# A change to a kernel

A Trainium2 kernel in raw Bass. Each change is traced through the code before it is run; then its result is given, and at the end why.

## The inputs

From the reference program:

~~~python
kernel_name = 'mk_xattn_ffn_d2_seqx_r8_d925c9'
~~~

The reference program's inputs, by name, type and shape:

~~~text
x: float32 [4, 512, 128]
ctx_1024: float32 [4, 77, 128]
L0_xattn_conv_w: float32 [4, 128, 128]
L0_xattn_conv_b: float32 [128]
L0_ffn_routing_W: float32 [8, 128]
L0_ffn_expert_bias: float32 [8]
L0_ffn_sW1: float32 [128, 64]
L0_ffn_sb1: float32 [64]
L0_ffn_sW2: float32 [64, 128]
L0_ffn_sb2: float32 [128]
L0_ffn_rW1: float32 [8, 128, 64]
L0_ffn_rb1: float32 [8, 64]
L0_ffn_rW2: float32 [8, 64, 128]
L0_ffn_rb2: float32 [8, 128]
L1_xattn_Wq: float32 [128, 128]
L1_xattn_bq: float32 [128]
L1_xattn_Wk: float32 [128, 128]
L1_xattn_bk: float32 [128]
L1_xattn_Wv: float32 [128, 128]
L1_xattn_bv: float32 [128]
L1_xattn_Wo: float32 [128, 128]
L1_xattn_bo: float32 [128]
L1_ffn_W_exp: float32 [128, 512]
L1_ffn_b_exp: float32 [512]
L1_ffn_up_weights: float32 [9, 256, 2, 2]
L1_ffn_up_bias: float32 [512]
L1_ffn_down_weights: float32 [9, 256, 2, 2]
L1_ffn_W_con: float32 [512, 128]
L1_ffn_b_con: float32 [128]
L1_ffn_down_bias: float32 [128]
~~~

## The kernel

This version passes the check below. Parts that the changes do not touch are left out, as marked.

~~~python
from contextlib import ExitStack
import concourse.bass as bass
from concourse import mybir
F32 = mybir.dt.float32
F32R = mybir.dt.float32r
BF16 = mybir.dt.bfloat16
ALU = mybir.AluOpType
ACT = mybir.ActivationFunctionType
AX = mybir.AxisListType
P = 128
EPS = 1e-5
def two_layer_block(nc, inp, out):
    x, ctx_in = inp["x"], inp["ctx_1024"]
    B, S, D = x.shape
    C = ctx_in.shape[1]
    NT = S // P
    RATE = inp["L0_xattn_conv_w"].shape[0]
    HALF = S // 2
    TC = (C - RATE) // RATE + 1
    E, HE = inp["L0_ffn_rb1"].shape
    NJ = E * HE // P
    HID = inp["L1_ffn_W_exp"].shape[1]
    NH = HID // P
    HEADS = 16
    HD = D // HEADS
    NG = D // 32
    HG = HEADS // NG
    SCALE = float(HD) ** -0.5
    NB = 3
    CUT1 = HALF - TC - P
    CUT3 = S - C - 3 * P
    CW = 96
    ctx = ExitStack()
    with ctx:
        def sb(name, shape, dt=F32):
            return ctx.enter_context(nc.sbuf_tensor(name, shape, dt))
        def sem(name):
            return ctx.enter_context(nc.semaphore(name))
        X = sb("X", [P, B, NT, D])
        XS = sb("XS", [P, B, NT, D])
# ... lines 41 to 43 left out
        convw = sb("convw", [P, RATE, D])
        comp = sb("comp", [P, B, D])
        convb = sb("convb", [1, D])
        convm = sb("convm", [1, P])
# ... lines 48 to 70 left out
        rows = sb("rows", [32, P])
        cols = sb("cols", [P, 32])
        w1 = sb("w1", [P, E * HE + HE])
        w2 = sb("w2", [P, NJ + 1, D])
# ... lines 75 to 94 left out
        wq = sb("wq", [P, D])
        wk = sb("wk", [P, D])
        wv = sb("wv", [P, D])
        wo = sb("wo", [P, D])
# ... lines 99 to 102 left out
        cx = sb("cx", [C, B, D])
        cxT = sb("cxT", [P, B * C])
        kf = sb("kf", [P, B * C])
        kh = sb("kh", [P, B * C], F32R)
        kl = sb("kl", [P, B * C], F32R)
        KR = sb("KR", [96, NG, B * C], F32R)
        hm = sb("hm", [96, HG])
        ones_p = sb("ones_p", [P, HG, C])
        KS = sb("KS", [P, NG, B, HG, C], F32R)
        VA = sb("VA", [C, B, HEADS, 32])
# ... lines 113 to 115 left out
        QS = sb("QS", [P, 2, NG, S], F32R)
# ... lines 117 to 119 left out
        RING = NJ
        expw = sil[0:C, 0:RING, :]
        US = sb("US", [P, 2, NG, S])
# ... lines 123 to 126 left out
        BW = sb("BW", [P, 3, 12, 2, 2])
        M = sb("M", [P, 2, 3, 8, 8])
        pa = sb("pa", [P, 2, 3, 32])
        pb = sb("pb", [P, 2, 3, 32])
        Mo = sb("Mo", [P, 3, 8, 8])
        MR = sb("MR", [P, 3, 2, NH, 8])
        mk0 = sb("mk0", [P, 16])
        mk1 = sb("mk1", [P, 2, 8])
        mk2 = sb("mk2", [P, 64])
        G0 = sb("G0", [P, 2, NH, P])
        G1 = sb("G1", [P, 2, NH, P])
        G2 = g[:, :, 0:NH, :].rearrange("p u t (v k) -> p u t v k", k=P)
        U = sb("U", [P, 2, NH, D + 2])
        V = sb("V", [P, 2, NH, D])
        wuh = sb("wuh", [P, HID], F32R)
        wul = mT[:, 0, :]
        nh, nl = qh, ql
        bup = sb("bup", [P, NH])
        bank = [ctx.enter_context(nc.psum_tensor(f"bank{i}", [P, S], F32)) for i in range(8)]
        bw_dram = nc.dram_tensor("bw_dram", (2, 4, 24, 32), F32, kind="Internal").ap()
        mid_dram = nc.dram_tensor("mid_dram", (8, P, 8), F32, kind="Internal").ap()
        mh_dram = nc.dram_tensor("mh_dram", (3, 2, HID, 8), F32, kind="Internal").ap()
        names = """ld_xc ld_conv ld_rows ld_w1 ld_w2 ld_bc ld_cx ld_wa ld_wk ld_wv ld_wexp ld_wcon bw_sorted ld_bw
        rows_z ident_ready consts_ready masks_ready cols_ps cols_ready pool_step dve_step act_step
        conv_ve conv_rstd conv_nrm conv_tp conv_T conv_ps s0_ve s0_ready xs_ready x1_done
        ve_ready rstd_ready ln_nrm tp_ps nT_ready logits_ps lg_ready compared ln_ready sp_ready
        beats_ready rank_ready a_ready cnat_z comb_ready combT_ps cT_ready combT_ready hid_ps silu_done gate_ps gated y_ps x2_done
        cxT_ps cxT_ready k_ps kf_ready k_split KR_ready KS_ready KS_ones v_ps VA_z VA_ready
        q_ps qf_ready q_split a_ps max_done mx_z mx_ready mT_ps mT_ready
        s_ps exp_done pv_done us_ready ut_ps an_ready anT_ps aT_ready o_ps bo_added x3_done
        ones_ready M_ready mid_stored M_sorted MR_ready G_ready wexpT_ps bf_ps bf_ready wup_ps wuh_ready wul_ready nl_ready bup_ready
        hid1_ps hid1_kept gelu_done y1_ps bfin_sum bfin_added x4_done stored""".split()
        s = {n: sem(n) for n in names}
        ld_x = [sem("ld_x_first"), sem("ld_x_rest")]
        ld_xs = [sem("ld_xs_first"), sem("ld_xs_rest")]
        ld_Q = [[sem(f"ld_Q{u}{q}") for q in range(NG)] for u in range(2)]
        ld_M = [sem(f"ld_M{u}") for u in range(2)]
        block = ctx.enter_context(nc.Block())
        R_RB1, R_SB1, R_BQ, R_BK, R_BE, R_UB, R_RW = 0, 4, 5, 6, 7, 11, 15
        NR = R_RW + E
        A_SLOTS = (1, 1, 2, 2, 3, 3, 4, 4, 5, 6, 6, 7, 7, 8, 9, 9)
        MT_SLOT = 10
        UT_SLOTS = (5, 6, 8, 9)
        EXP_SLOTS = (11, 12, 13, 14)
        GATE_BANKS = (4, 5, 2, 3)
        def T_SLOT(b):
            return 4 if b < 0 else 1
        def Q_SLOT(b):
            return 6 if b < 0 else 3
        def BF_SLOTS(b):
            return (1, 3, 12) if b < 0 else (11, 13, 15)
        def T_BANK(k):
            return 0 if k < 2 * B else 2 if k < 2 * B + 2 else 4 + k % 2
        def A_BANK(k):
            return 2 + k % (4 if k < NT * NG else 2)
        def BF_BANK(k, part):
            return ((6, 7, 6) if k == 0 else (2, 3, 2))[part]
        @block.sync
        def _(sp_):
            dma = sp_.dma_start
            def load_shifted(b0, b1):
                bs = slice(b0, b1)
                for t in range(2):
                    dma(XS[:, bs, t, :], x[bs, TC + P * t:TC + P * t + P, :].rearrange("b p d -> p b d")).then_inc(ld_xs[b0 > 0], 16)
                dma(XS[:, bs, 2, :], x[bs, HALF + C:HALF + C + P, :].rearrange("b p d -> p b d")).then_inc(ld_xs[b0 > 0], 16)
                dma(XS[0:CUT3, bs, 3, :], x[bs, HALF + C + P:S, :].rearrange("b p d -> p b d")).then_inc(ld_xs[b0 > 0], 16)
                dma(XS[CUT3:P, bs, 3, :], ctx_in[bs, :, :].rearrange("b p d -> p b d")).then_inc(ld_xs[b0 > 0], 16)
            def load_stream(b0, b1):
                dma(X[:, b0:b1, :, :].rearrange("p b t d -> p (b t) d"),
                    x[b0:b1].rearrange("b (t p) d -> p (b t) d", p=P)).then_inc(ld_x[b0 > 0], 16)
            def row(name):
                return inp[name].rearrange("(a d) -> a d", a=1)
# ... lines 199 to 208 left out
            for r, src in ((R_RW, inp["L0_ffn_routing_W"]), (R_RB1, inp["L0_ffn_rb1"].rearrange("(j e) h -> j (e h)", j=NJ)),
                           (R_BQ, row("L1_xattn_bq")), (R_BK, row("L1_xattn_bk")),
                           (R_BE, inp["L1_ffn_b_exp"].rearrange("(a d) -> a d", d=P)),
                           (R_UB, inp["L1_ffn_up_bias"].rearrange("(a d) -> a d", d=P))):
# ... lines 213 to 216 left out
            dma(w1[:, E * HE:], inp["L0_ffn_sW1"]).then_inc(s["ld_w1"], 16)
            dma(wk[:, :], inp["L1_xattn_Wk"]).then_inc(s["ld_wk"], 16)
            load_stream(1, B)
            dma(wv[:, :], inp["L1_xattn_Wv"]).then_inc(s["ld_wv"], 16)
# ... lines 221 to 225 left out
            W = [inp["L1_ffn_up_weights"], inp["L1_ffn_down_weights"]]
# ... lines 227 to 263 left out
            def stack_q(b, gq):
                u = b % 2
                sp_.wait_ge(s["q_split"], b + 1)
                if b >= 2:
                    sp_.wait_ge(s["exp_done"], HEADS * (b - 2) + HG * (gq + 1))
                r = slice(32 * gq, 32 * gq + 32)
                for at, src in ((0, qh), (32, qh), (64, ql)):
                    dma(QS[at:at + 32, u, gq, :].bitcast(F32), src[r, u, :].bitcast(F32)).then_inc(ld_Q[u][gq], 16)
            def stack_max(b):
                u = b % 2
                sp_.wait_ge(s["mT_ready"], b + 1)
                if b >= 2:
                    sp_.wait_ge(s["exp_done"], HEADS * (b - 1))
                for gq in range(NG):
                    dma(QS[96:128, u, gq, :].bitcast(F32), mT[32 * gq:32 * gq + 32, u, :].bitcast(F32)).then_inc(ld_M[u], 16)
# ... lines 279 to 294 left out
        def _(pool):
            gp = nc.gpsimd
            n = [0]
            def step(ins):
                n[0] += 1
                ins.then_inc(s["pool_step"], 1)
                pool.wait_ge(s["pool_step"], n[0])
            gp.memset(rows[:, :], 0.0).then_inc(s["rows_z"], 1)
            step(gp.memset(ident[:, :], 0.0))
# ... lines 304 to 319 left out
            def shift_scales(b):
                pool.wait_ge(s["s0_ve"], b + 1)
                gp.tensor_tensor(smean[:, b, :], smv[:, b, :, 0], nkeep[:, :], ALU.mult)
                step(gp.tensor_tensor(srs[:, b, :], sve[:, b, :], mhalf[:, :], ALU.pow))
                gp.tensor_tensor(sbias[:, b, :], smean[:, b, :], srs[:, b, :], ALU.mult)
                step(gp.tensor_tensor(sscale[:, b, :], srs[:, b, :], keep[:, :], ALU.mult))
                gp.tensor_tensor(sscale[:, b, :], sscale[:, b, :], raw[:, :], ALU.add).then_inc(s["s0_ready"], 1)
            def rstd_of(k):
                pool.wait_ge(s["ve_ready"], k + 1)
                gp.tensor_tensor(rstd[:, k % 2, :], ve[:, k % 2, :], mhalf[:, :], ALU.pow).then_inc(s["rstd_ready"], 1)
            def count_beaten(b):
                pool.wait_ge(s["compared"], b + 1)
                step(gp.tensor_tensor(ties[:, :, :, :].rearrange("p t e f -> p t (e f)"),
                                      ties[:, :, :, :].rearrange("p t e f -> p t (e f)"),
                                      tri[:, :, :].rearrange("p e f -> p (e f)").unsqueeze(1).broadcast_to((P, NT, E * E)), ALU.mult))
                gp.tensor_tensor(beats[:, :, :, :].rearrange("p t e f -> p (t e f)"),
                                 beats[:, :, :, :].rearrange("p t e f -> p (t e f)"),
                                 ties[:, :, :, :].rearrange("p t e f -> p (t e f)"), ALU.add).then_inc(s["beats_ready"], 1)
            def roots_of(b):
                pool.wait_ge(s["sp_ready"], b + 1)
                gp.tensor_tensor(roots[:, :, :], top[:, :, 0:2], phalf[:, :, :], ALU.pow).then_inc(s["a_ready"], 1)
            pool.wait_ge(s["conv_ve"], 1)
            gp.tensor_tensor(crs[:, :], cve[:, :], mhalf[0:B * TC, :], ALU.pow).then_inc(s["conv_rstd"], 1)
            shift_scales(0)
            step(gp.memset(tri[:, :, :], 1.0))
# ... lines 345 to 356 left out
            step(gp.tensor_copy(M[:, 0, 2, :, :], M[:, 0, 0, :, :]))
            pool.wait_ge(s["rstd_ready"], 1)
            step(gp.memset(ones_p[96:128, :, :], 0.0))
            for at in (0, HG):
# ... lines 361 to 364 left out
            last.then_inc(s["ones_ready"], 1)
            pool.wait_ge(s["ones_ready"], 1)
            shift_scales(2)
            def block_stage(m):
                if m == 0:
                    pool.wait_ge(s["ld_bw"], 16 * 6)
                lo = 2 ** m
                hi = 4 // lo
                src, dst = m % 2, 1 - m % 2
                for d in range(3):
                    Mi = M[:, src, d, :, :].rearrange("p i (h c l) -> p i h c l", c=2, l=lo)
                    Wm = BW[:, d, m::3, :, :] if d == 1 else BW[:, d, 4 * m:4 * m + 4, :, :]
                    for r in range(2):
                        for c, t_ in ((0, pa), (1, pb)):
                            w_ = Wm[:, :, r, c].rearrange("p (h l) -> p h l", l=lo).unsqueeze(1).broadcast_to((P, 8, hi, lo))
                            o_ = t_[:, r, d, :].rearrange("p (i h l) -> p i h l", i=8, l=lo)
                            last = gp.tensor_tensor(o_, Mi[:, :, :, c, :], w_, ALU.mult)
                step(last)
                for d in range(3):
                    Mn = M[:, dst, d, :, :].rearrange("p i (h c l) -> p i h c l", c=2, l=lo)
                    for r in range(2):
                        a_ = pa[:, r, d, :].rearrange("p (i h l) -> p i h l", i=8, l=lo)
                        b_ = pb[:, r, d, :].rearrange("p (i h l) -> p i h l", i=8, l=lo)
                        last = gp.tensor_tensor(Mn[:, :, :, r, :], a_, b_, ALU.add)
                step(last)
            def blocks_out():
                step(gp.tensor_copy(Mo[0:64, :, :, :].rearrange("p d i j -> p (d i j)"), M[0:64, 1, :, :, :].rearrange("p d i j -> p (d i j)")))
                for d in range(3):
                    last = gp.tensor_copy(Mo[64:128, d, :, :], M[64:128, 1, d, :, :].rearrange("p i j -> p j i"))
                last.then_inc(s["M_ready"], 1)
                pool.wait_ge(s["M_ready"], 1)
            def head_keys(gqs):
                pool.wait_ge(s["KR_ready"], 16 * 3 * NG)
                pool.wait_ge(s["masks_ready"], 1)
                for gq in gqs:
                    for b in range(B):
                        gp.tensor_tensor(KS[0:96, gq, b, :, :],
                                         KR[:, gq, C * b:C * b + C].bitcast(F32).unsqueeze(1).broadcast_to((96, HG, C)),
                                         hm[:, :].unsqueeze(2).broadcast_to((96, HG, C)), ALU.mult).then_inc(s["KS_ready"], 1)
            def digit_matrix(u, d):
                for t in range(NH):
                    if d == 0:
                        last = gp.tensor_tensor(G0[:, u, t, :].rearrange("p (k j) -> p k j", j=8),
                                                MR[:, 0, u, t, :].unsqueeze(1).broadcast_to((P, 16, 8)),
                                                mk0[:, :].unsqueeze(2).broadcast_to((P, 16, 8)), ALU.mult)
                    elif d == 1:
                        for b6 in range(2):
                            last = gp.tensor_tensor(G1[:, u, t, 64 * b6:64 * b6 + 64].rearrange("p (j k) -> p j k", k=8),
                                                    MR[:, 1, u, t, :].unsqueeze(2).broadcast_to((P, 8, 8)),
                                                    mk1[:, b6, :].unsqueeze(1).broadcast_to((P, 8, 8)), ALU.mult)
                    else:
                        last = gp.tensor_tensor(G2[:, u, t, :, :].rearrange("p v (c k) -> p (v c) k", k=64),
                                                MR[:, 2, u, t, :].unsqueeze(2).broadcast_to((P, 8, 64)),
                                                mk2[:, :].unsqueeze(1).broadcast_to((P, 8, 64)), ALU.mult)
                last.then_inc(s["G_ready"], 1)
            def add_row(b, k, row_, done):
                pool.wait_ge(s["ln_nrm"], k)
                gp.tensor_tensor(X[:, b, :, :], X[:, b, :, :], row_[:, :].unsqueeze(1).broadcast_to((P, NT, D)),
                                 ALU.add).then_inc(s[done], 1)
            for b in range(B):
                count_beaten(b)
                roots_of(b)
                rstd_of(b + 1)
                if b == 0:
                    shift_scales(3)
                if b == 1:
                    block_stage(0)
                    block_stage(1)
                if b == 2:
                    block_stage(2)
                    blocks_out()
                    head_keys((0,))
                    gp.memset(mx[:, :, :, :].bitcast(F32), 0.0).then_inc(s["mx_z"], 1)
            head_keys((1, 2, 3))
            pool.wait_ge(s["MR_ready"], 16 * 3)
            digit_matrix(0, 0)
            rstd_of(B + 1)
            pool.wait_ge(s["y_ps"], B)
            digit_matrix(1, 2)
            digit_matrix(0, 1)
            digit_matrix(1, 1)
            pool.wait_ge(s["ld_bc"], 48)
            add_row(0, B + 1, bob, "bo_added")
            digit_matrix(0, 2)
            digit_matrix(1, 0)
            add_row(1, B + 2, bob, "bo_added")
            gp.tensor_tensor(bfin[:, :], bfin[:, :], bfin2[:, :], ALU.add).then_inc(s["bfin_sum"], 1)
            for b in range(2, B):
                rstd_of(B + b)
                add_row(b, B + b + 1, bob, "bo_added")
            pool.wait_ge(s["bfin_sum"], 1)
            for b in range(B):
                rstd_of(2 * B + b)
                add_row(b, 2 * B + b + 1, bfin, "bfin_added")
        @block.scalar
        def _(act_):
            sc = nc.scalar
            n = [0]
            def step(ins):
                n[0] += 1
                ins.then_inc(s["act_step"], 1)
                act_.wait_ge(s["act_step"], n[0])
            def copy_nT(k):
                act_.wait_ge(s["tp_ps"], k + 1)
                to = nT if k < 2 * B else nh
                sc.copy(to[:, k % 2, :], bank[T_BANK(k)][:, :]).then_inc(s["nT_ready"], 1)
            def copy_q(b):
                act_.wait_ge(s["q_ps"], b + 1)
                if b >= 1:
                    act_.wait_ge(s["q_split"], b)
                sc.activation(qf[:, :], bank[min(b, 1)][:, :], ACT.Identity, bias=cols[:, R_BQ:R_BQ + 1]).then_inc(s["qf_ready"], 1)
            def shift_rows(b):
                act_.wait_ge(s["s0_ready"], b + 1)
                for t in range(NT):
                    last = sc.activation(XS[:, b, t, :], XS[:, b, t, :], ACT.Identity, scale=sscale[:, b, t:t + 1], bias=sbias[:, b, t:t + 1])
                last.then_inc(s["xs_ready"], 1)
            sc.preload_act_table_set("natural_log_exp_and_others")
            act_.wait_ge(s["conv_tp"], 1)
            act_.wait_ge(s["consts_ready"], 1)
            sc.copy(cpad[:, :, :, CUT1:P].rearrange("p b r j -> p r b j"),
                    bank[5][:, 0:RATE * B * TC].rearrange("p (r b j) -> p r b j", r=RATE, b=B)).then_inc(s["conv_T"], 1)
            shift_rows(0)
            act_.wait_ge(s["cxT_ps"], 1)
            sc.copy(cxT[:, :], bank[5][:, 0:B * C]).then_inc(s["cxT_ready"], 1)
            shift_rows(1)
            act_.wait_ge(s["cols_ps"], 1)
            sc.copy(cols[:, 0:NR], bank[7][:, 0:NR]).then_inc(s["cols_ready"], 1)
            copy_nT(0)
            for b in range(B):
                if b:
                    sc.preload_act_table_set("natural_log_exp_and_others")
                act_.wait_ge(s["lg_ready"], b + 1)
                step(sc.activation(el[:, :, :], nlg[:, :, :], ACT.Exp))
                sc.activation(rt[:, :, :], el[:, :, :], ACT.Ln, bias=1.0).then_inc(s["ln_ready"], 1)
                for j in range(NJ + 1):
                    if b == 0 and j == NJ:
                        act_.wait_ge(s["k_ps"], 1)
                        sc.activation(kf[:, :], bank[7][:, 0:B * C], ACT.Identity, bias=cols[:, R_BK:R_BK + 1]).then_inc(s["kf_ready"], 1)
                    if b and j == NJ:
                        copy_nT(b + 1)
                    act_.wait_ge(s["hid_ps"], (NJ + 1) * b + j + 1)
                    hb = bank[2 + ((NJ + 1) * b + j) % 2]
                    if j < NJ:
                        if b >= 1:
                            act_.wait_ge(s["gated"], NJ * (2 * b - 1) + j + 1)
                        sc.activation(sil[:, j, :], hb[:, :], ACT.Silu,
                                      bias=cols[:, R_RB1 + j:R_RB1 + j + 1]).then_inc(s["silu_done"], 1)
                    else:
                        if b >= 2:
                            act_.wait_ge(s["y_ps"], b - 1)
                        sc.activation(g[0:HE, b % 2, NJ, :], hb[0:HE, :], ACT.Silu,
                                      bias=cols[0:HE, R_SB1:R_SB1 + 1]).then_inc(s["silu_done"], 1)
                act_.wait_ge(s["combT_ps"], b + 1)
                sc.copy(cT24[:, :], bank[6][0:NB * E, 0:S // 2].bitcast(BF16)).then_inc(s["cT_ready"], 1)
                sc.copy(g[HE:HE + E + 1, b % 2, NJ, :], bank[1][HE:HE + E + 1, :]).then_inc(s["combT_ready"], 1)
                if b == 0:
                    copy_nT(b + 1)
                if b + 2 < B:
                    shift_rows(b + 2)
                if b >= 2:
                    if b == B - 1:
                        copy_q(0)
                    act_.wait_ge(s["ones_ready"], 1)
                    for gq in (2 * b - 4, 2 * b - 3):
                        last = sc.copy(KS[96:128, gq, :, :, :].rearrange("p b i c -> p b (i c)"),
                                       ones_p[96:128, :, :].rearrange("p i c -> p (i c)").unsqueeze(1).broadcast_to((32, B, HG * C)))
                    last.then_inc(s["KS_ones"], 1)
            act_.wait_ge(s["wexpT_ps"], 1)
            sc.copy(U[:, 0, :, 0:D], bank[7][:, :].rearrange("p (t d) -> p t d", t=NH))
            sc.copy(U[:, 0, :, D:D + 2], cols[:, R_BE:R_BE + NH].unsqueeze(2).broadcast_to((P, NH, 2))).then_inc(s["bf_ready"], 1)
            def copy_butterfly(c):
                k, part = divmod(c, 3)
                act_.wait_ge(s["bf_ps"], c + 1)
                if part < 2:
                    sc.copy(U[:, (k + 1) % 2, 2 * part:2 * part + 2, :],
                            bank[BF_BANK(k, part)][:, 0:2 * (D + 2)].rearrange("p (t d) -> p t d", t=2)).then_inc(s["bf_ready"], 1)
                else:
                    sc.copy(V[:, (k + 1) % 2, :, :], bank[BF_BANK(k, part)][:, :].rearrange("p (t d) -> p t d", t=NH)).then_inc(s["bf_ready"], 1)
            def weights_of(h):
                act_.wait_ge(s["s_ps"], h + 1)
                if h >= RING:
                    act_.wait_ge(s["pv_done"], h - RING + 1)
                sc.activation(expw[:, h % RING, :], bank[4 + h % 2][0:C, :], ACT.Exp, scale=SCALE).then_inc(s["exp_done"], 1)
            def copy_values(q):
                act_.wait_ge(s["pv_done"], HG * (q + 1))
                if q >= 2 * NG:
                    act_.wait_ge(s["ut_ps"], NT * (q // NG - 1))
                sc.copy(US[:, q // NG % 2, q % NG, :], bank[6 + q % 2][:, :]).then_inc(s["us_ready"], 1)
            for b in range(-1, B):
                for i in range(HEADS):
# ... lines 555 to 559 left out
                    if i == T_SLOT(b) and b + 2 < B:
                        copy_nT(B + b + 2)
                    if i == Q_SLOT(b) and b + 2 < B:
                        copy_q(b + 2)
                    if i == MT_SLOT and b + 1 < B:
                        act_.wait_ge(s["mT_ps"], b + 2)
                        if b >= 1:
                            act_.wait_ge(ld_M[(b + 1) % 2], 16 * NG * ((b + 1) // 2))
                        sc.copy(mT[:, (b + 1) % 2, :], bank[0][:, :]).then_inc(s["mT_ready"], 1)
                    if b <= 1 and i in BF_SLOTS(b):
                        copy_butterfly(3 * (b + 1) + BF_SLOTS(b).index(i))
                    if b == 2 and i == MT_SLOT + 1:
                        act_.wait_ge(s["wup_ps"], 1)
                        sc.copy(wuh[:, :], bank[2][:, :]).then_inc(s["wuh_ready"], 1)
                    if i == 8 and b == B - 1:
                        copy_nT(2 * B)
                    if i == 15 and b >= 1:
                        act_.wait_ge(s["anT_ps"], b)
                        sc.copy(aT[:, (b - 1) % 2, :], bank[0][:, :]).then_inc(s["aT_ready"], 1)
            copy_values(NG * B - 1)
            def gelu(k):
                b, j = divmod(k, NH)
                if b:
                    act_.wait_ge(s["hid1_ps"], k + 1)
                else:
                    act_.wait_ge(s["hid1_kept"], k + 1)
                if k == 0:
                    act_.wait_ge(s["bup_ready"], 1)
                if b >= 2:
                    act_.wait_ge(s["y1_ps"], b - 1)
                src = bank[2 + k % 2] if b else g[:, 0, j, :]
                sc.activation(g[:, b % 2, j, :], src[:, :], ACT.Gelu, bias=bup[:, j:j + 1]).then_inc(s["gelu_done"], 1)
            copy_nT(2 * B + 1)
            for j in range(NH):
                gelu(j)
            act_.wait_ge(s["anT_ps"], B)
            sc.copy(aT[:, (B - 1) % 2, :], bank[0][:, :]).then_inc(s["aT_ready"], 1)
            for b in range(1, B):
                for j in range(NH):
                    if j == 2 and b + 1 < B:
                        copy_nT(2 * B + b + 1)
                    gelu(NH * b + j)
        @block.vector
        def _(dve):
            v = nc.vector
            n = [0]
            def step(ins):
                n[0] += 1
                ins.then_inc(s["dve_step"], 1)
                dve.wait_ge(s["dve_step"], n[0])
            def moments(src, st, mv_, ve_, ready):
                for t in range(NT):
                    last = v.bn_stats(st[:, t, :], src(t))
                step(last)
                for t in range(NT):
                    last = v.bn_aggr(mv_[:, t, :], st[:, t, :])
                step(last)
                v.tensor_scalar(ve_, mv_[:, :, 1], EPS, None, ALU.add).then_inc(s[ready], 1)
            def shift_moments(b):
                dve.wait_ge(ld_xs[b > 0], 80)
                moments(lambda t: XS[:, b, t, :], stat[:, :, :], smv[:, b, :, :], sve[:, b, :], "s0_ve")
            def shift_add(b):
                dve.wait_ge(s["xs_ready"], b + 1)
                dve.wait_ge(ld_x[b > 0], 16)
                step(v.tensor_tensor(X[:, b, :, :], X[:, b, :, :], XS[:, b, :, :], ALU.add))
                if b == 0:
                    dve.wait_ge(s["conv_ps"], 1)
                    v.tensor_tensor(X[:, 0, 1, :], X[:, 0, 1, :], bank[4][:, 0:D], ALU.add).then_inc(s["x1_done"], 1)
                else:
                    v.tensor_tensor(X[:, b, 1, :], X[:, b, 1, :], comp[:, b, :], ALU.add).then_inc(s["x1_done"], 1)
                dve.wait_ge(s["x1_done"], b + 1)
            def stream_moments(b, k):
                moments(lambda t: X[:, b, t, :], stat[:, :, :], mv[:, k % 2, :, :], ve[:, k % 2, :], "ve_ready")
            def scale_rows(b, k):
                u = k % 2
                dve.wait_ge(s["rstd_ready"], k + 1)
                if k >= 2:
                    dve.wait_ge(s["tp_ps"], k - 1)
                for t in range(NT):
                    last = v.tensor_scalar(nrm[:, u, t, :], X[:, b, t, :], mv[:, u, t, 0:1], rstd[:, u, t:t + 1], ALU.subtract, ALU.mult)
                last.then_inc(s["ln_nrm"], 1)
            def normalise(b, k):
                stream_moments(b, k)
                scale_rows(b, k)
            def logits(b):
                dve.wait_ge(s["logits_ps"], b + 1)
                if b == 0:
                    dve.wait_ge(s["ld_rows"], 16 * 8)
                else:
                    dve.wait_ge(s["beats_ready"], b)
                step(v.tensor_tensor(lg[:, :, :], bank[0][:, 0:NT * E].rearrange("p (t e) -> p t e", e=E),
                                     ebias[:, :].unsqueeze(1).broadcast_to((P, NT, E)), ALU.add))
                v.scalar_tensor_tensor(out=nlg[:, :, :], in0=lg[:, :, :], scalar=-1.0, in1=lg[:, :, :],
                                       op0=ALU.mult, op1=ALU.min).then_inc(s["lg_ready"], 1)
                other = lg[:, :, :].unsqueeze(2).broadcast_to((P, NT, E, E))
                own = lg[:, :, :].unsqueeze(3).broadcast_to((P, NT, E, E))
                v.tensor_tensor(beats[:, :, :, :], other, own, ALU.is_gt)
                v.tensor_tensor(ties[:, :, :, :], other, own, ALU.is_equal).then_inc(s["compared"], 1)
            def softplus(b):
                dve.wait_ge(s["ln_ready"], b + 1)
                v.scalar_tensor_tensor(out=sp[:, :, :], in0=lg[:, :, :], scalar=0.0, in1=rt[:, :, :],
                                       op0=ALU.max, op1=ALU.add)
                step(v.tensor_scalar(res[:, 0, :, :], el[:, :, :], 1.0, -1.0, ALU.add, ALU.add))
                step(v.tensor_tensor(res[:, 1, :, :], el[:, :, :], res[:, 0, :, :], ALU.subtract))
                step(v.tensor_tensor(sp[:, :, :], sp[:, :, :], res[:, 1, :, :], ALU.add))
                if b >= 1:
                    dve.wait_ge(s["a_ready"], b)
                for t in range(NT):
                    last = v.max(top[:, t, :], sp[:, t, :])
                last.then_inc(s["sp_ready"], 1)
            def ranks(b):
                dve.wait_ge(s["beats_ready"], b + 1)
                v.tensor_reduce(rank[:, :, :], beats[:, :, :, :], axis=AX.X, op=ALU.add).then_inc(s["rank_ready"], 1)
            def combine(b):
                dve.wait_ge(s["a_ready"], b + 1)
# ... lines 675 to 683 left out
                step(last)
                step(v.tensor_tensor(comb, res[:, 0, :, :], res[:, 1, :, :], ALU.add))
                step(v.tensor_copy(c24[:, :, 0, :], comb))
                step(v.tensor_tensor(res[:, 0, :, :], comb, c24[:, :, 0, :], ALU.subtract))
                step(v.tensor_copy(c24[:, :, 1, :], res[:, 0, :, :]))
                v.tensor_tensor(c24[:, :, 2, :], res[:, 0, :, :], c24[:, :, 1, :], ALU.subtract).then_inc(s["comb_ready"], 1)
            def split_q(b):
                u = b % 2
                dve.wait_ge(s["qf_ready"], b + 1)
                if b >= 2:
                    for gq in range(NG):
                        dve.wait_ge(ld_Q[u][gq], 48 * (b // 2))
                step(v.tensor_copy(qh[:, u, :], qf[:, :]))
                v.tensor_tensor(ql[:, u, :], qf[:, :], qh[:, u, :].bitcast(F32), ALU.subtract).then_inc(s["q_split"], 1)
            def gate(b, half):
                for j in range(NJ):
                    if half == 0:
                        dve.wait_ge(s["gate_ps"], NJ * b + j + 1)
                        dve.wait_ge(s["silu_done"], (NJ + 1) * b + j + 1)
                        if b >= 2:
                            dve.wait_ge(s["y_ps"], b - 1)
                    c = slice(HALF * half, HALF * half + HALF)
                    v.tensor_tensor(g[:, b % 2, j, c], sil[:, j, c], bank[GATE_BANKS[j]][:, c], ALU.mult).then_inc(s["gated"], 1)
            def add_to_stream(b, src, done):
                v.tensor_tensor(X[:, b, :, :].rearrange("p t d -> p (t d)"), X[:, b, :, :].rearrange("p t d -> p (t d)"),
                                src[:, :], ALU.add).then_inc(s[done], 1)
            def add_y(b):
                dve.wait_ge(s["y_ps"], b + 1)
                add_to_stream(b, bank[6], "x2_done")
            dve.wait_ge(s["ident_ready"], 1)
            v.tensor_copy(identb[:, :], ident[:, :])
            v.tensor_reduce(mk0[:, :], ident[:, :].rearrange("p (k j) -> p k j", j=8), axis=AX.X, op=ALU.add)
            v.tensor_reduce(mk1[:, :, :], ident[:, :].rearrange("p (b j k) -> p b k j", b=2, k=8), axis=AX.X, op=ALU.add)
            v.tensor_tensor(mk2[:, :], ident[:, 0:64], ident[:, 64:128], ALU.add)
            v.tensor_reduce(hm[:, :], ident[0:96, :].rearrange("p (b i d) -> p i b d", b=NG, d=HD), axis=AX.XY, op=ALU.add)
            step(v.tensor_reduce(sel8[:, :], ident[0:NB * E, 0:NB * E].rearrange("p (s e) -> p e s", s=NB), axis=AX.X, op=ALU.add))
            v.tensor_copy(sel[:, :, :], sel8[:, :].unsqueeze(2).broadcast_to((NB * E, E, HE))).then_inc(s["masks_ready"], 1)
            dve.wait_ge(s["ld_xc"], 16 * B)
            moments(lambda r: xc[:, r, :], cstat[:, :, :], cmv[:, :, :], cve[:, :], "conv_ve")
            shift_moments(0)
            dve.wait_ge(s["conv_rstd"], 1)
            for r in range(RATE):
                last = v.tensor_scalar(xcn[:, r, :], xc[:, r, :], cmv[:, r, 0:1], crs[:, r:r + 1], ALU.subtract, ALU.mult)
            last.then_inc(s["conv_nrm"], 1)
            shift_moments(1)
            shift_add(0)
            normalise(0, 0)
            shift_moments(2)
            dve.wait_ge(s["conv_ps"], B)
            step(v.tensor_copy(comp[:, 1:B, :].rearrange("p b d -> p (b d)"), bank[6][:, D:B * D]))
            shift_add(1)
            for b in range(B):
                logits(b)
                softplus(b)
                if 1 <= b < B - 1:
                    shift_add(b + 1)
                if b == B - 1:
                    dve.wait_ge(s["x2_done"], 1)
                stream_moments((b + 1) % B, b + 1)
                ranks(b)
                if b >= 1:
                    add_y(b - 1)
                if b >= 1:
                    scale_rows((b + 1) % B, b + 1)
                combine(b)
                if b == 0:
                    scale_rows(b + 1, b + 1)
                    dve.wait_ge(s["v_ps"], 1)
                    dve.wait_ge(s["ld_wv"], 32)
                    dve.wait_ge(s["VA_z"], 1)
                    for b_ in range(B):
                        last = v.tensor_tensor(VA[:, b_, :, 0:HD], bank[5][0:C, D * b_:D * b_ + D].rearrange("p (h d) -> p h d", d=HD),
                                               bvb[0:C, :].rearrange("p (h d) -> p h d", d=HD), ALU.add)
                    last.then_inc(s["VA_ready"], 1)
                    shift_moments(3)
                gate(b, 0)
                if b == B - 1:
                    split_q(0)
                gate(b, 1)
                if b == 0:
                    dve.wait_ge(s["kf_ready"], 1)
                    step(v.tensor_copy(kh[:, :], kf[:, :]))
                    v.tensor_tensor(kl[:, :], kf[:, :], kh[:, :].bitcast(F32), ALU.subtract).then_inc(s["k_split"], 1)
            def maximum(b, k):
                gq, t = divmod(k, NT)
                k = NT * NG * b + k
                dve.wait_ge(s["a_ps"], k + 1)
                v.tensor_reduce(nm[:, t, HG * gq:HG * gq + HG], bank[A_BANK(k)][:, 0:HG * C].rearrange("p (i c) -> p i c", i=HG),
                                axis=AX.X, op=ALU.max, negate=True).then_inc(s["max_done"], 1)
            def split_max(b):
                dve.wait_ge(s["max_done"], NT * NG * (b + 1))
                if b == 0:
                    dve.wait_ge(s["mx_z"], 1)
                else:
                    dve.wait_ge(s["mT_ps"], b)
                nm_ = nm[:, :, :].rearrange("p t (q i) -> p t q i", i=HG)
                step(v.tensor_copy(mx[:, :, :, 0:HG], nm_))
                v.tensor_tensor(mx[:, :, :, HG:2 * HG], nm_, mx[:, :, :, 0:HG].bitcast(F32), ALU.subtract).then_inc(s["mx_ready"], 1)
            def divide(b, t):
                dve.wait_ge(s["ut_ps"], NT * b + t + 1)
                if b >= 1:
                    dve.wait_ge(s["anT_ps"], b)
                pt = bank[t % 2][:, :].rearrange("p (h c) -> p h c", c=32)
                step(v.reciprocal(rec[:, t % 2, :], pt[:, :, HD]))
                v.tensor_tensor(an[:, t, :].rearrange("p (h d) -> p h d", d=HD), pt[:, :, 0:HD],
                                rec[:, t % 2, :].unsqueeze(2).broadcast_to((P, HEADS, HD)), ALU.mult).then_inc(s["an_ready"], 1)
            def add_o(b):
                dve.wait_ge(s["o_ps"], b + 1)
                dve.wait_ge(s["bo_added"], b + 1)
                add_to_stream(b, bank[1], "x3_done")
            def low_terms(k):
                dve.wait_ge(s["nT_ready"], k + 1)
                v.tensor_tensor(nl[:, k % 2, :], bank[T_BANK(k)][:, :], nh[:, k % 2, :].bitcast(F32), ALU.subtract).then_inc(s["nl_ready"], 1)
            def keep_hidden(j):
                dve.wait_ge(s["hid1_ps"], j + 1)
                v.tensor_copy(g[:, 0, j, :], bank[2 + j % 2][:, :]).then_inc(s["hid1_kept"], 1)
# ... lines 800 to 802 left out
            for b in range(-1, B):
# ... lines 804 to 831 left out
                if b == 2:
                    dve.wait_ge(s["wuh_ready"], 1)
                    v.tensor_tensor(wul, bank[2][:, :], wuh[:, :].bitcast(F32), ALU.subtract).then_inc(s["wul_ready"], 1)
                    dve.wait_ge(s["bf_ready"], 1 + 8)
                    v.tensor_tensor(bup[:, :], U[:, 1, :, D], cols[:, R_UB:R_UB + NH], ALU.add).then_inc(s["bup_ready"], 1)
                if b + 3 < B:
                    dve.wait_ge(s["x2_done"], b + 4)
# ... lines 839 to 856 left out
        def _(pe):
            mm, tp = nc.tensor.matmul, nc.tensor.transpose
            def compress(b):
                cb = bank[6 if b else 4]
                for r in range(RATE):
                    mm(cb[:, P * b:P * b + P], cpad[:, b, r, :], convw[:, r, :], start=(r == 0), stop=False)
                mm(cb[:, P * b:P * b + P], convm[:, :], convb[:, :], start=False, stop=True).then_inc(s["conv_ps"], 1)
            pe.wait_ge(s["ident_ready"], 1)
            pe.wait_ge(s["conv_nrm"], 1)
            for r in range(RATE):
                last = tp(bank[5][:, r * B * TC:(r + 1) * B * TC], xcn[:, r, :], ident[0:B * TC, 0:B * TC])
            last.then_inc(s["conv_tp"], 1)
            pe.wait_ge(s["ld_conv"], 32)
            pe.wait_ge(s["conv_T"], 1)
            compress(0)
            pe.wait_ge(s["ld_cx"], 16)
# ... lines 873 to 879 left out
            def transposed_rows(k):
                pe.wait_ge(s["ln_nrm"], k + 1)
                for t in range(NT):
                    last = tp(bank[T_BANK(k)][:, P * t:P * t + P], nrm[:, k % 2, t, :], ident[:, :])
                last.then_inc(s["tp_ps"], 1)
            def route(b):
                pe.wait_ge(s["nT_ready"], b + 1)
                if b == 0:
                    pe.wait_ge(s["cols_ready"], 1)
                for t in range(NT):
                    last = mm(bank[0][:, E * t:E * t + E], nT[:, b % 2, P * t:P * t + P], cols[:, R_RW:R_RW + E], start=True, stop=True)
                last.then_inc(s["logits_ps"], 1)
            def query(b):
                pe.wait_ge(s["nT_ready"], B + b + 1)
                if b == 0:
                    pe.wait_ge(s["ld_wa"], 32)
                mm(bank[min(b, 1)][:, :], wq[:, :], nT[:, (B + b) % 2, :], start=True, stop=True).then_inc(s["q_ps"], 1)
            transposed_rows(0)
            compress(3)
            route(0)
            for b in range(B):
                u = b % 2
                if b == 0:
                    pe.wait_ge(s["ld_w1"], 32)
                for j in range(NJ + 1):
                    if b == 0 and j == 2:
                        pe.wait_ge(s["ld_wk"], 16)
                        pe.wait_ge(s["cxT_ready"], 1)
                        mm(bank[7][:, 0:B * C], wk[:, :], cxT[:, :], start=True, stop=True).then_inc(s["k_ps"], 1)
                    if b == 0 and j == NJ:
                        pe.wait_ge(s["ld_wv"], 32)
                        for b_ in range(B):
                            last = mm(bank[5][0:C, D * b_:D * b_ + D], cxT[:, C * b_:C * b_ + C], wv[:, :], start=True, stop=True)
                        last.then_inc(s["v_ps"], 1)
                    if b and j == NJ:
                        pe.wait_ge(s["compared"], b + 1)
                        transposed_rows(b + 1)
                    k = (NJ + 1) * b + j
                    m = P if j < NJ else HE
                    if j >= 2:
                        pe.wait_ge(s["silu_done"], k - 1)
                    mm(bank[2 + k % 2][0:m, :], w1[:, P * j:P * j + m], nT[:, u, :], start=True, stop=True).then_inc(s["hid_ps"], 1)
                pe.wait_ge(s["comb_ready"], b + 1)
                if b == 0:
                    pe.wait_ge(s["masks_ready"], 1)
                    pe.wait_ge(s["x1_done"], 2)
                else:
                    pe.wait_ge(s["x2_done"], b)
                for t in range(NT):
                    tp(bank[1][0:CW, P * t:P * t + P], cnat[:, t, :], ident[:, :])
                    last = tp(bank[6][0:NB * E, P // 2 * t:P // 2 * t + P // 2].bitcast(BF16), c24[:, t, :, :].rearrange("p s e -> p (s e)"), identb[:, :])
                last.then_inc(s["combT_ps"], 1)
                if 1 <= b < B - 1:
                    route(b + 1)
                elif b:
                    query(0)
                pe.wait_ge(s["cT_ready"], b + 1)
                if b == 0:
                    pe.wait_ge(s["VA_ready"], 1)
                for j in range(NJ):
                    if j >= 2:
                        pe.wait_ge(s["silu_done"], (NJ + 1) * (b + 1))
                    mm(bank[GATE_BANKS[j]][:, :], sel[:, 2 * j:2 * j + 2, :].rearrange("p e h -> p (e h)"), cT24[:, :],
                       start=True, stop=True).then_inc(s["gate_ps"], 1)
                if b == 1:
                    pe.wait_ge(s["ld_wexp"], 16)
                    pe.wait_ge(s["kf_ready"], 1)
                    for t in range(NH):
                        last = tp(bank[7][:, P * t:P * t + P], wexp[:, P * t:P * t + P], ident[:, :])
                    last.then_inc(s["wexpT_ps"], 1)
                if b == 0:
                    pe.wait_ge(s["ld_w2"], 64)
                    pe.wait_ge(s["compared"], b + 1)
                    transposed_rows(b + 1)
                pe.wait_ge(s["combT_ready"], b + 1)
                for t in range(NT):
                    if b == 0 and t == 1:
                        route(b + 1)
                    for j in [NJ] + list(range(NJ)):
                        kk = P if j < NJ else HE + E + 1
                        if t % 2 == 0 and j < NJ:
                            pe.wait_ge(s["gated"], NJ * (2 * b + t // 2) + j + 1)
                        last = mm(bank[6][:, P * t:P * t + P], g[0:kk, u, j, P * t:P * t + P], w2[0:kk, j, :],
                                  start=(j == NJ), stop=(j == NJ - 1))
                last.then_inc(s["y_ps"], 1)
            def butterfly(c):
# ... lines 966 to 981 left out
                for i, t in enumerate((2 * part, 2 * part + 1) if up else range(NH)):
                    for t_ in (range(NH) if d == 2 else (t,)):
                        m = G2[:, 1 - up, t_, t, :] if d == 2 else (G0, G1)[d][:, 1 - up, t, :]
                        last = mm(o[:, w * i:w * i + w], m, src[:, t_, :], start=(t_ == 0 or d < 2), stop=(t_ == NH - 1 or d < 2))
                last.then_inc(s["bf_ps"], 1)
            def score(b, k):
# ... lines 988 to 998 left out
                if k >= n_:
                    pe.wait_ge(s["max_done"], k - n_ + 1)
                mm(bank[A_BANK(k)][:, 0:HG * C], QS[0:96, u, gq, P * t:P * t + P],
                   KS[0:96, gq, b, :, :].rearrange("p i c -> p (i c)"), start=True, stop=True).then_inc(s["a_ps"], 1)
            def shifted_score(h):
                b, i = divmod(h, HEADS)
                gq = i // HG
                if i == 0:
                    pe.wait_ge(ld_M[b % 2], 16 * NG * (b // 2 + 1))
                if h == 0:
                    pe.wait_ge(s["KS_ones"], 2)
                    pe.wait_ge(s["x2_done"], B)
                if h >= 2:
                    pe.wait_ge(s["exp_done"], h - 1)
                mm(bank[4 + h % 2][0:C, :], KS[:, gq, b, i % HG, :], QS[:, b % 2, gq, :], start=True, stop=True).then_inc(s["s_ps"], 1)
            def weighted(h):
                b, i = divmod(h, HEADS)
                q, at = h // HG, 32 * (h % HG)
                pe.wait_ge(s["exp_done"], h + 1)
                if q >= 2:
                    pe.wait_ge(s["us_ready"], q - 1)
                mm(bank[6 + q % 2][at:at + 32, :], VA[:, b, i, :], expw[:, h % RING, :], start=True, stop=True).then_inc(s["pv_done"], 1)
            def rows_of_values(b, t):
                pe.wait_ge(s["us_ready"], NG * (b + 1))
                if t >= 2:
                    pe.wait_ge(s["an_ready"], NT * b + t - 1)
                if t == 1 and b:
                    pe.wait_ge(s["x3_done"], b)
                if t == 1 and b + 3 < B:
                    pe.wait_ge(s["qf_ready"], b + 4)
                for gq in range(NG):
                    last = tp(bank[t % 2][:, P * gq:P * gq + P], US[:, b % 2, gq, P * t:P * t + P], ident[:, :])
                last.then_inc(s["ut_ps"], 1)
            def attended(b):
                pe.wait_ge(s["an_ready"], NT * (b + 1))
                if b + 2 < B:
                    pe.wait_ge(s["mT_ready"], b + 3)
                for t in range(NT):
                    last = tp(bank[0][:, P * t:P * t + P], an[:, t, :], ident[:, :])
                last.then_inc(s["anT_ps"], 1)
            def project(b):
                pe.wait_ge(s["aT_ready"], b + 1)
                for t in range(NT):
                    last = mm(bank[1][:, P * t:P * t + P], aT[:, b % 2, P * t:P * t + P], wo[:, :], start=True, stop=True)
                last.then_inc(s["o_ps"], 1)
            def maxima_by_rows(b):
                pe.wait_ge(s["mx_ready"], b + 1)
                if b >= 2:
                    pe.wait_ge(s["an_ready"], NT * (b - 2) + 3)
                for t in range(NT):
                    last = tp(bank[0][:, P * t:P * t + P], mx[:, t, :, :].bitcast(F32).rearrange("p q c -> p (q c)"), ident[:, :])
                last.then_inc(s["mT_ps"], 1)
            def expand(k):
                b, j = divmod(k, NH)
                pe.wait_ge(s["nT_ready"], 2 * B + b + 1)
                pe.wait_ge(s["nl_ready"], b + 1)
                if 2 <= k < NH + 2:
                    pe.wait_ge(s["hid1_kept"], k - 1)
                elif k >= 2:
                    pe.wait_ge(s["gelu_done"], k - 1)
                o, w = bank[2 + k % 2][:, :], slice(P * j, P * j + P)
                mm(o, wuh[:, w], nh[:, b % 2, :], start=True, stop=False)
                mm(o, wul[:, w], nh[:, b % 2, :], start=False, stop=False)
                mm(o, wuh[:, w], nl[:, b % 2, :], start=False, stop=True).then_inc(s["hid1_ps"], 1)
            for b in range(-1, B):
                for i in range(HEADS):
# ... lines 1065 to 1133 left out
def kernel(**inputs):
# ... lines 1135 to 1139 left out
    for name, a in inputs.items():
        a = np.ascontiguousarray(a)
        arrays[f"in_{name}"] = a
        aps[name] = nc.dram_tensor(f"in_{name}", a.shape, mybir.dt.from_np(a.dtype), kind="ExternalInput").ap()
    shape = arrays["in_x"].shape
    out = nc.dram_tensor("out_x", shape, F32, kind="ExternalOutput").ap()
# ... lines 1146 to 1149 left out
~~~

## The check

Each version is built for the chip and then run in the instruction-level simulator with its race detector on. The run must end, and the outputs must be finite and agree with the reference within bounds. A version can fail by a data race, a semaphore race, a deadlock, NaN or inf, wrong values, a read of memory that it has not written, or a refusal by the build. The simulator fills memory that was never written with NaN and refuses most reads of bytes that still belong to an earlier tile. The race detector takes semaphore waits and drains, with what follows from them, as order. Queue order serves between TensorE's matmuls and transposes, except in the row-tile case below; on another engine it does not order a compute instruction's write after an earlier compute instruction's read, whatever the distance. It also counts as data races, when nothing orders them, two engines on one PSUM bank and 32-partition quadrant, reads included; two matmuls from different row tiles of one tiling mode into one bank and quadrant; and two Pool instructions in which different Q7 cores both read or both write the same 16 partitions, the cores being counted from each operand's start partition. A wait on an engine's compute instruction covers its earlier compute instructions. Most reads of SBUF or PSUM bytes last written under another tensor's name are refused, padding included.

## Change 1, to the kernel above

~~~diff
--- before.py
+++ after.py
@@ -148,7 +148,7 @@
         mh_dram = nc.dram_tensor("mh_dram", (3, 2, HID, 8), F32, kind="Internal").ap()
         names = """ld_xc ld_conv ld_rows ld_w1 ld_w2 ld_bc ld_cx ld_wa ld_wk ld_wv ld_wexp ld_wcon bw_sorted ld_bw
         rows_z ident_ready consts_ready masks_ready cols_ps cols_ready pool_step dve_step act_step
-        conv_ve conv_rstd conv_nrm conv_tp conv_T conv_ps s0_ve s0_ready xs_ready x1_done
+        conv_ve conv_rstd conv_nrm conv_tp conv_T conv_ps s0_ve s0_ready xs_ready comp_ready x1_done x1_rest
         ve_ready rstd_ready ln_nrm tp_ps nT_ready logits_ps lg_ready compared ln_ready sp_ready
         beats_ready rank_ready a_ready cnat_z comb_ready combT_ps cT_ready combT_ready hid_ps silu_done gate_ps gated y_ps x2_done
         cxT_ps cxT_ready k_ps kf_ready k_split KR_ready KS_ready KS_ones v_ps VA_z VA_ready
@@ -421,12 +421,19 @@
                 pool.wait_ge(s["ln_nrm"], k)
                 gp.tensor_tensor(X[:, b, :, :], X[:, b, :, :], row_[:, :].unsqueeze(1).broadcast_to((P, NT, D)),
                                  ALU.add).then_inc(s[done], 1)
+            def shift_add(b):
+                pool.wait_ge(s["xs_ready"], b + 1)
+                pool.wait_ge(ld_x[1], 16)
+                pool.wait_ge(s["comp_ready"], 1)
+                step(gp.tensor_tensor(X[:, b, :, :], X[:, b, :, :], XS[:, b, :, :], ALU.add))
+                gp.tensor_tensor(X[:, b, 1, :], X[:, b, 1, :], comp[:, b, :], ALU.add).then_inc(s["x1_rest"], 1)
             for b in range(B):
                 count_beaten(b)
                 roots_of(b)
                 rstd_of(b + 1)
                 if b == 0:
                     shift_scales(3)
+                    shift_add(2)
                 if b == 1:
                     block_stage(0)
                     block_stage(1)
@@ -500,8 +507,6 @@
                     if b == 0 and j == NJ:
                         act_.wait_ge(s["k_ps"], 1)
                         sc.activation(kf[:, :], bank[7][:, 0:B * C], ACT.Identity, bias=cols[:, R_BK:R_BK + 1]).then_inc(s["kf_ready"], 1)
-                    if b and j == NJ:
-                        copy_nT(b + 1)
                     act_.wait_ge(s["hid_ps"], (NJ + 1) * b + j + 1)
                     hb = bank[2 + ((NJ + 1) * b + j) % 2]
                     if j < NJ:
@@ -514,6 +519,8 @@
                             act_.wait_ge(s["y_ps"], b - 1)
                         sc.activation(g[0:HE, b % 2, NJ, :], hb[0:HE, :], ACT.Silu,
                                       bias=cols[0:HE, R_SB1:R_SB1 + 1]).then_inc(s["silu_done"], 1)
+                if b:
+                    copy_nT(b + 1)
                 act_.wait_ge(s["combT_ps"], b + 1)
                 sc.copy(cT24[:, :], bank[6][0:NB * E, 0:S // 2].bitcast(BF16)).then_inc(s["cT_ready"], 1)
                 sc.copy(g[HE:HE + E + 1, b % 2, NJ, :], bank[1][HE:HE + E + 1, :]).then_inc(s["combT_ready"], 1)
@@ -730,12 +737,15 @@
             normalise(0, 0)
             shift_moments(2)
             dve.wait_ge(s["conv_ps"], B)
-            step(v.tensor_copy(comp[:, 1:B, :].rearrange("p b d -> p (b d)"), bank[6][:, D:B * D]))
+            v.tensor_copy(comp[:, 1:B, :].rearrange("p b d -> p (b d)"), bank[6][:, D:B * D]).then_inc(s["comp_ready"], 1)
+            dve.wait_ge(s["comp_ready"], 1)
             shift_add(1)
             for b in range(B):
                 logits(b)
                 softplus(b)
-                if 1 <= b < B - 1:
+                if b == 1:
+                    dve.wait_ge(s["x1_rest"], b)
+                if b == 2:
                     shift_add(b + 1)
                 if b == B - 1:
                     dve.wait_ge(s["x2_done"], 1)
@@ -911,14 +921,14 @@
                         for b_ in range(B):
                             last = mm(bank[5][0:C, D * b_:D * b_ + D], cxT[:, C * b_:C * b_ + C], wv[:, :], start=True, stop=True)
                         last.then_inc(s["v_ps"], 1)
-                    if b and j == NJ:
-                        pe.wait_ge(s["compared"], b + 1)
-                        transposed_rows(b + 1)
                     k = (NJ + 1) * b + j
                     m = P if j < NJ else HE
                     if j >= 2:
                         pe.wait_ge(s["silu_done"], k - 1)
                     mm(bank[2 + k % 2][0:m, :], w1[:, P * j:P * j + m], nT[:, u, :], start=True, stop=True).then_inc(s["hid_ps"], 1)
+                if b:
+                    pe.wait_ge(s["compared"], b + 1)
+                    transposed_rows(b + 1)
                 pe.wait_ge(s["comb_ready"], b + 1)
                 if b == 0:
                     pe.wait_ge(s["masks_ready"], 1)
~~~

### Trace

1. Diff, in order.
   - Names: adds semaphores `comp_ready` and `x1_rest`; `x1_done` stays.
   - Pool: a new `shift_add(b)` waits `xs_ready`, `ld_x[1]` and `comp_ready`, adds XS and then `comp` into X, and increments `x1_rest`. It is called once, as `shift_add(2)`, in trip b=0 after `shift_scales(3)`.
   - Scalar: `copy_nT(b + 1)` for b≥1 moves from before the j=NJ silu to after the j loop (bank 0, `nT`).
   - Vector setup: the `comp` copy increments `comp_ready` instead of `dve_step`, with a wait for 1.
   - Vector loop: b=1 now waits `x1_rest` for 1; only b=2 calls the vector `shift_add(b + 1)`. Before, b=1 and b=2 both did.
   - Tensor: `transposed_rows(b + 1)` for b≥1, with its `compared` wait, moves after the hidden matmuls.

2. Constants. `shift_scales` is called with literals up to 3, and the `comp` copy takes `bank[6][:, D:B*D]`, in which `compress(3)` fills the last block P*3 to P*4, so B=4 and D=128. `T_BANK` has NT=4 blocks of 128 in a 512-column bank. `NJ` is 4, as the four `GATE_BANKS` are indexed by j.

3. `comp_ready`: is the data ordered for both readers? The vector copy into `comp` increments it to 1. The vector queue waits for 1 before its own `shift_add(1)`, and Pool waits for 1 before reading `comp[:, 2, :]`. The old `step` was replaced by an equal completion wait, and the local counter `n[0]` stays in line because neither the counter nor `dve_step` moves. Bank 6 is next written by the c24 transposes in tensor trip b=0, behind `x1_done` ≥ 2, which follows the copy. Closed.

4. Pool `shift_add(2)`, operands: X, XS and comp are all SBUF fp32 and start at partition 0, which is legal for GpSimd. The first add is a `step`, so its completion is waited before the second add reads `X[:, 2, 1, :]`. Each Q7 core keeps its own 16 partitions in both instructions. X[:, 2] is loaded by the DMA of `load_stream(1, B)`, a single 16 on `ld_x[1]`; XS[:, 2] is last written by scalar `shift_rows(2)`, the third `xs_ready`. No operand is unwritten.

5. Does the Pool wait `xs_ready` ≥ 3 close a cycle in trip 0? The third increment comes from scalar trip b=0, after `copy_nT(1)`.
   - That needs `tp_ps` 2, hence `ln_nrm` 2, hence `rstd_ready` 2, which Pool's `rstd_of(1)` has issued before.
   - `shift_rows(2)` also needs `s0_ready` 3, from `shift_scales(2)`, earlier on Pool.
   - `comb_ready` 1 needs `a_ready` 1, from `roots_of(0)`, also earlier.
   - `shift_scales(3)` needs `s0_ve` 4, from `shift_moments(3)` in vector trip 0, after `VA_ready`; no Pool work after this point is needed, as far as the printed lines show.

   So Pool passes and `x1_rest` becomes 1.

6. Vector trip b=1: `logits(1)` waits `beats_ready` 1, already given. `softplus(1)` waits `ln_ready` 2 and `a_ready` 1. Then `dve.wait_ge(s["x1_rest"], b)` asks for 1 and gets it. `stream_moments(2, 2)` reads X[:, 2] after the completed Pool add, so that read is ordered. Pool's `count_beaten(1)` comes after `shift_add(2)` and needs `compared` 2, issued before the vector wait. No circle.

7. Moved transposes, b=1. Tensor: hidden j=0..4 have k=5..9, banks 3,2,3,2,3; j≥2 wait `silu_done` k-1. Then `compared` 2 and `transposed_rows(2)` into bank 0.
   - The `lg` add read bank 0 before `compared` could rise, and the wait covers it.
   - Scalar: silu j=4 waits `hid_ps` 10, now issued before the transposes, then `copy_nT(2)` waits `tp_ps` 3. Both queues carry the same order, so no inversion.
   - `copy_nT(2)` writes nT[:, 0], last read by trip 0's hidden matmuls, which precede the transposes on the tensor queue. `route(2)` waits `nT_ready` 3 before rewriting bank 0.
   - `scale_rows(2, 2)` waits `tp_ps` 1, met long before.
   - In trip b=3, `transposed_rows(4)` reads ln_nrm 5; `query(0)` waits `nT_ready` 5 before writing bank 0.

   The relocation holds on these lines.

8. Does the removal of one vector `shift_add` disturb a count? The unchanged vector body ends:
   `v.tensor_tensor(X[:, b, 1, :], ..., comp[:, b, :], ALU.add).then_inc(s["x1_done"], 1)` and `dve.wait_ge(s["x1_done"], b + 1)`.
   Run by hand:
   - `shift_add(0)`: `x1_done` 0→1, wait 1, met.
   - `shift_add(1)`: 1→2, wait 2, met.
   - Pool `shift_add(2)`: increments `x1_rest` only; `x1_done` stays 2.
   - Vector trip b=2, `shift_add(3)`: `xs_ready` must be 4. Scalar `shift_rows(3)` is in its trip b=1 and waits `s0_ready` 4, given by Pool. The adds run, `x1_done` 2→3, then the wait asks for b + 1 = 4.

9. Could anything else supply the fourth increment? Every printed producer of `x1_done` is in the two branches of this vector function. The diff adds none, and in the version before it the four calls gave exactly 1, 2, 3, 4 against waits 1, 2, 3, 4. An extra producer in the omitted lines would have made those waits loose; none is shown, and the omitted part of `combine` lies behind waits on `a_ready`. The value stays 3.

10. Consequence: the vector queue stops inside `shift_add(3)`, before `stream_moments(3, 3)`, `ranks(2)`, `add_y(1)` and `combine(2)`. `ve_ready` stays at 3, so Pool stops in `rstd_of(3)` at `ve_ready` ≥ 4. Tensor stops in `transposed_rows(3)` at `ln_nrm` ≥ 4, and scalar in `copy_nT(3)` at `tp_ps` ≥ 4. `x2_done` 2 never comes. Every engine waits.

11. Is a race met earlier? `x1_rest` has one producer, one increment and one consumer; `comp_ready` likewise has a single increment. X[:, 2] has no other toucher between its load and trip 1 in the printed lines. Adding semaphores by two leaves the total below the 256 on the core, of which some are reserved: about 110 names plus a dozen in lists. No earlier fault is found.

12. Weighing: the transfer of entry 2 to Pool is well ordered for data, and the moved transposes close. The certain fault, on every schedule, is the vector wait for `x1_done` ≥ 4 when only three increments exist. The forecast is a hang in vector trip b=2.

Verdict before the run: it deadlocks (chance of passing: 3 in 100).

### Result

The version deadlocked.

~~~text
DeadlockException: Deadlock detected!
simulate(): machine quiescent with 44 timeline(s) still parked — deadlock:
  core 0 I-119: parked on SemWait { wait: SyncWait { sync_type: semaphore, id: 191, ant_name: Some("M_ready"), wait_mode: sem_ge_imm, wait_value: Some(1), wait_reg: None }, receive_overhead_ns: 0 }
  core 0 I-1271: parked on SemWait { wait: SyncWait { sync_type: semaphore, id: 133, ant_name: Some("x1_done"), wait_mode: sem_ge_imm, wait_value: Some(4), wait_reg: None }, receive_overhead_ns: 7 }
  core 0 I-2030: parked on SemWait { wait: SyncWait { sync_type: semaphore, id: 137, ant_name: Some("ln_nrm"), wait_mode: sem_ge_imm, wait_value: Some(4), wait_reg: None }, receive_overhead_ns: 29 }
[cut]
~~~

## Trying a fix

Step 8 found this fault: I-1271 is the vector wait of `shift_add(3)` for `x1_done` ≥ 4, which stands at 3 because Pool counts batch 2 on `x1_rest`. I-2030, `ln_nrm` ≥ 4, is step 10's tensor wait. Batch 2 must again count on `x1_done`.

~~~diff
--- before.py
+++ after.py
@@ -149,5 +149,5 @@
         names = """ld_xc ld_conv ld_rows ld_w1 ld_w2 ld_bc ld_cx ld_wa ld_wk ld_wv ld_wexp ld_wcon bw_sorted ld_bw
         rows_z ident_ready consts_ready masks_ready cols_ps cols_ready pool_step dve_step act_step
-        conv_ve conv_rstd conv_nrm conv_tp conv_T conv_ps s0_ve s0_ready xs_ready comp_ready x1_done x1_rest
+        conv_ve conv_rstd conv_nrm conv_tp conv_T conv_ps s0_ve s0_ready xs_ready comp_ready x1_done
         ve_ready rstd_ready ln_nrm tp_ps nT_ready logits_ps lg_ready compared ln_ready sp_ready
         beats_ready rank_ready a_ready cnat_z comb_ready combT_ps cT_ready combT_ready hid_ps silu_done gate_ps gated y_ps x2_done
@@ -427,5 +427,5 @@
                 pool.wait_ge(s["comp_ready"], 1)
                 step(gp.tensor_tensor(X[:, b, :, :], X[:, b, :, :], XS[:, b, :, :], ALU.add))
-                gp.tensor_tensor(X[:, b, 1, :], X[:, b, 1, :], comp[:, b, :], ALU.add).then_inc(s["x1_rest"], 1)
+                gp.tensor_tensor(X[:, b, 1, :], X[:, b, 1, :], comp[:, b, :], ALU.add).then_inc(s["x1_done"], 1)
             for b in range(B):
                 count_beaten(b)
@@ -745,5 +745,5 @@
                 softplus(b)
                 if b == 1:
-                    dve.wait_ge(s["x1_rest"], b)
+                    dve.wait_ge(s["x1_done"], b + 2)
                 if b == 2:
                     shift_add(b + 1)
~~~

Pool supplies the third `x1_done`, trip 1 waits for 3, and `shift_add(3)` makes 4. Two engines now increment one semaphore, but Pool's increment follows its wait for `compared` 1, which the vector queue issues after `x1_done` reached 2. The waits for 1 and 2 therefore cannot count it early, and the fourth follows the wait for 3. Overlays in left-out lines and a second hidden fault remain the risk; a pass is likely. Chance of passing: 87 in 100.

The patched version passed the check.

The run confirms that the patched version ends with correct values; it was not run on a chip. The patch cures the fault and keeps Pool's add of batch 2, giving up only the separate name `x1_rest`. "Batch 2 must again count on `x1_done`" is too strong: by the printed lines, capping the wait in the vector `shift_add` at 3 would also serve. No run tested a hunk alone.

## Why change 1 failed

The deciding rule is the code's arithmetic: a wait for `b + 1` counts one increment for every entry up to b, so moving one entry's increment to another name leaves the later waits short. Before the change, the vector call for entry 2 supplied that increment. A chip would hang too: the Trainium skill's page on debugging hangs names unsatisfiable semaphore waits as a cause (not run).

The trace in hindsight. The forecast of the trace was right, and step 8 decided it. Recounted: `ve_ready` 3 against 4, `ln_nrm` 3 against 4, and hidden k=5..9 in trip 1 on banks 3,2,3,2,3 all agree with the code. The failing version's name list holds 112 semaphores plus 14 in lists, in keeping with step 11's rough figures. Step 9 left open a producer in omitted lines; the parked wait settles that none brought the count to 4. Step 5 rested partly on printed lines only; the vector reaching its wait for 4 shows that Pool's `shift_add(2)` completed. The patched version keeps that Pool call and the transposes moved in step 7, and it passed, so the run bears out steps 3 to 7 in their result. The trace named no second fault, and the run showed none.

To carry over. When one iteration of a helper moves to another engine with a new semaphore, recount every remaining wait on the old semaphore, whether its threshold is a constant or follows the loop index as `b + 1` does here, against the increments that semaphore still gets.
